# A change to a kernel

A Trainium2 kernel in Tile. Each change is traced through the code before it is run; then its result is given, and at the end why.

## The inputs

From the reference program:

~~~python
kernel_name = 'mk_adaln_d1_jaxref_r8_268de6'
~~~

The reference program's inputs, by name, type and shape:

~~~text
L0_attn_x: float32 [4, 512, 128]
L0_attn_norm_w: float32 [128]
L0_attn_in_w: float32 [512, 128]
L0_attn_in_b: float32 [512]
L0_attn_dwa_k: float32 [256, 1, 4]
L0_attn_dwa_b: float32 [256]
L0_attn_A: float32 [256, 16]
L0_attn_Bm: float32 [16, 256]
L0_attn_sym_k: float32 [256, 1, 9]
L0_attn_sym_b: float32 [256]
L0_attn_pw_w: float32 [256, 256]
L0_attn_pw_b: float32 [256]
L0_attn_ha_w: float32 [128, 256]
L0_attn_ha_b: float32 [128]
L0_attn_hb_w: float32 [128, 256]
L0_attn_hb_b: float32 [128]
L0_attn_fuse_w: float32 [256, 256]
L0_attn_fuse_b: float32 [256]
L0_attn_out_w: float32 [128, 256]
L0_attn_out_b: float32 [128]
L0_ffn_router_w: float32 [160, 128]
L0_ffn_expert_bias: float32 [160]
L0_ffn_w_gate: float32 [160, 64, 128]
L0_ffn_w_down: float32 [160, 128, 64]
L0_ffn_w_gate_shared: float32 [64, 128]
L0_ffn_w_down_shared: float32 [128, 64]
L0_c: float32 [4, 128]
L0_wmod: float32 [128, 768]
~~~

## The kernel

This version passes the check below.

~~~python
from contextlib import ExitStack, nullcontext
import concourse.bass as bass
import concourse.tile as tile
from concourse import mybir
from concourse._compat import with_exitstack
from concourse.bass import ds, ts
from concourse.masks import make_identity
F32 = mybir.dt.float32
BF16 = mybir.dt.bfloat16
I32 = mybir.dt.int32
U32 = mybir.dt.uint32
AF = mybir.ActivationFunctionType
ALU = mybir.AluOpType
AX = mybir.AxisListType
PSUM = bass.MemoryType.PSUM
P = 128
B, L, D = 4, 512, 128
DI, DS, DC = 256, 16, 4
KS = 2 * DC + 1
PAD = KS // 2
E, INTER, TOPK = 160, 64, 8
ROUTED_SCALE = 2.5
BLK = 64
NPAIR = E // 2
NOV = 56
GP = 8
OWN = E * BLK
ROWS = OWN + NOV * P
NGO = NPAIR // GP
NCH, ECH = 4, E // 4
JCH = ECH // 2
NT = L // P
MARK = 2.0**23
VECS = {}
MATS = {}
def _columns(table, widths):
    at = 0
    for name, n in widths:
        table[name] = slice(at, at + n)
        at += n
    return at
NVEC = _columns(
    VECS,
    [
        ("cT", B), ("norm_w", 1), ("in_b", 4), ("dwa_k", 2 * DC), ("dwa_b", 2), ("sym_k", 2 * KS),
        ("sym_b", 2), ("pw_b", 2), ("ha_b", 1), ("hb_b", 1), ("fuse_b", 2),
    ],
)
NMAT = _columns(
    MATS,
    [
        ("out_wT", 2 * D), ("router_wT", E), ("w_gsT", INTER), ("A", 2 * DS), ("BmT", 2 * DS),
        ("in_wT", 2 * DI), ("pw_w", 2 * DI), ("ha_wT", DI), ("hb_wT", DI),
        ("fuse_wT", 2 * DI),
    ],
)
NKEEP = MATS["BmT"].stop
@with_exitstack
def adaln_block(
    ctx: ExitStack, tc: tile.TileContext, x_rows, vecs, wmod, mats, lines, w_gd, w_dsT, w_ov, out_rows
):
    nc = tc.nc
    const = ctx.enter_context(tc.tile_pool(name="const", bufs=1))
    work = ctx.enter_context(tc.tile_pool(name="work", bufs=2))
    moe = ctx.enter_context(tc.tile_pool(name="moe", bufs=2))
    ps_m = [ctx.enter_context(tc.tile_pool(name=f"ps_m{i}", bufs=2, space=PSUM)) for i in range(2)]
    ps_x = ctx.enter_context(tc.tile_pool(name="ps_x", bufs=2, space=PSUM))
    ps_y = ctx.enter_context(tc.tile_pool(name="ps_y", bufs=2, space=PSUM))
    dram = ctx.enter_context(tc.tile_pool(name="dram", bufs=1, space=bass.MemoryType.DRAM))
    def rows_of(t, b):
        return t[ds(b * L, L), :].rearrange("(t p) f -> p t f", t=NT)
    def bank(i, name):
        return ps_m[i % 2].tile([P, 512], F32, tag="a", name=name)
    def tiles(ap):
        return ap.rearrange("p (t f) -> p t f", t=NT)
    def own(b, shape, dtype, tag, name):
        return work.tile(shape, dtype, tag=f"{tag}{b % 2}", name=f"{name}_{b}", bufs=1)
    def resident(g, shape, name):
        return const.tile(shape, F32, tag=f"w{g}", name=name)
    x_sb = [work.tile([P, NT, D], F32, tag="base", name=f"x{b}", bufs=B) for b in range(B)]
    vec = const.tile([P, NVEC], F32, name="vec")
    nc.sync.dma_start(vec, vecs)
    nc.sync.dma_start(x_sb[0], rows_of(x_rows, 0))
    early = resident(NGO - 2, [P, 2 * GP * P], "early")
    zero, silu_t, wmod_sb = early[:, 0 : 4 * D], early[:, ds(4 * D, 4 * D)], early[:, ds(8 * D, 6 * D)]
    nc.scalar.dma_start(wmod_sb, wmod)
    mat0 = resident(NGO - 1, [P, NMAT - NKEEP], "mat0")
    nc.sync.dma_start(mat0, mats[:, ds(NKEEP, NMAT - NKEEP)])
    mat = const.tile([P, NKEEP], F32, name="mat")
    nc.sync.dma_start(mat, mats[:, 0:NKEEP])
    line = own(1, [1, E + D], F32, "low", "line")
    nc.scalar.dma_start(line, lines)
    wds = const.tile([INTER, D], F32, name="wds")
    nc.scalar.dma_start(wds, w_dsT)
    nc.sync.dma_start(x_sb[1], rows_of(x_rows, 1))
    nc.vector.memset(zero, 0.0)
    tables, results = [], []
    for i in range(2):
        t = dram.tile([ROWS, D], F32, tag=f"table{i}", name=f"table{i}")
        tables.append(t)
        t = dram.tile([ROWS, D], F32, tag=f"result{i}", name=f"result{i}")
        results.append(t)
    def clear(i):
        nc.sync.dma_start(
            tables[i].rearrange("(p i r) f -> p i (r f)", p=P, r=4),
            zero.unsqueeze(1).to_broadcast([P, ROWS // P // 4, 4 * D]),
        )
    clear(0)
    for b in range(2, B):
        nc.sync.dma_start(x_sb[b], rows_of(x_rows, b))
    clear(1)
    def v(name, i=0):
        at = VECS[name].start + i
        return vec[:, at : at + 1]
    def m(name):
        at = MATS[name]
        if at.start < NKEEP:
            return mat[:, at]
        return mat0[:, at.start - NKEEP : at.stop - NKEEP]
    ident = const.tile([P, P], F32, name="ident")
    make_identity(nc, ident)
    ones_e = const.tile([P, E], F32, name="ones_e")
    nc.vector.memset(ones_e, 1.0)
    ones = ones_e[0:1, 0:P]
    minus_half = const.tile([P, NT], F32, name="minus_half")
    nc.vector.memset(minus_half, -0.5)
    epsilon = {}
    for eps in (1e-5, 1e-6):
        epsilon[eps] = const.tile([P, 1], F32, tag=f"eps{eps}", name=f"eps{len(epsilon)}")
        nc.vector.memset(epsilon[eps], eps)
    ones16 = const.tile([P, P], BF16, name="ones16")
    nc.vector.memset(ones16, 1.0)
    tri = const.tile([P, P], BF16, name="tri")
    nc.gpsimd.affine_select(
        out=tri, in_=ones16, compare_op=ALU.is_gt, fill=0.0, base=0, pattern=[[1, P]], channel_multiplier=-1
    )
    mark = const.tile([P, P], BF16, name="mark")
    nc.vector.tensor_scalar_mul(mark, ident, MARK)
    i_e = own(1, [P, E], I32, "s", "i_e")
    nc.gpsimd.iota(i_e, pattern=[[1, E]], base=0, channel_multiplier=0)
    i_q = const.tile([P, 1], I32, name="i_q")
    nc.gpsimd.iota(i_q, pattern=[[0, 1]], base=0, channel_multiplier=1)
    key_own = const.tile([P, E], F32, name="key_own")
    nc.vector.tensor_copy(key_own, i_e)
    far = const.tile([P, E], F32, name="far")
    nc.vector.tensor_scalar(far, key_own, -float(BLK), float(OWN - BLK), ALU.mult, ALU.add)
    nc.vector.tensor_scalar_mul(key_own, key_own, 2.0**15 + BLK)
    iota_q = const.tile([P, 1], F32, name="iota_q")
    nc.vector.tensor_copy(iota_q, i_q)
    short = const.tile([1, 2], I32, name="short")
    silu_c = const.tile([P, B], F32, name="silu_c")
    nc.scalar.activation(silu_c, vec[:, VECS["cT"]], AF.Silu)
    silu_t = silu_t.rearrange("p (b c) -> p b c", b=B)
    nc.vector.tensor_copy(silu_t, silu_c.unsqueeze(2).to_broadcast([P, B, P]))
    gb_tok = const.tile([P, B, D], F32, name="gb_tok")
    def away_from_zero(b, g):
        sign = own(b, [P, D], F32, "fm", "sign")
        nc.vector.tensor_scalar(sign, g, 0.0, 2.0, ALU.is_ge, ALU.mult)
        size = own(b, [P, D], F32, "s", "size")
        nc.vector.scalar_tensor_tensor(size, g, -1.0, g, ALU.mult, ALU.max)
        nc.vector.tensor_scalar_max(size, size, 0.25)
        nc.vector.scalar_tensor_tensor(g, sign, -1.0, size, ALU.add, ALU.mult)
    def modulation(b):
        mod = own(b, [P, 5, D], F32, "mod", "mod")
        for i in range(2):
            pm = bank(b, f"pm{b}_{i}")
            nc.tensor.matmul(pm[:, 0 : 3 * D], silu_t[:, b, :], wmod_sb[:, ds(i * 3 * D, 3 * D)], start=True, stop=True)
            n = (3 - i) * D
            nc.scalar.copy(mod[:, ds(3 * i, 3 - i), :].rearrange("p k f -> p (k f)"), pm[:, 0:n])
            if i:
                nc.scalar.copy(gb_tok[:, b, :], pm[:, ds(2 * D, D)])
            nc.vector.tensor_scalar_add(mod[:, 3 * i + 1, :], mod[:, 3 * i + 1, :], 1.0)
            away_from_zero(b, gb_tok[:, b, :] if i else mod[:, 2, :])
        return mod
    def wide(ap):
        return ap.unsqueeze(1).to_broadcast([P, NT, D])
    def inverse_root(early_norm, out, x, scale, eps):
        if early_norm:
            nc.vector.tensor_scalar(out, x, scale, eps, ALU.mult, ALU.add)
            nc.gpsimd.tensor_tensor(out, out, minus_half, ALU.pow)
        else:
            nc.scalar.activation(out, x, AF.Sqrt, bias=epsilon[eps], scale=scale)
            nc.vector.reciprocal(out, out)
    def normed(b, x, name):
        st = own(b, [P, NT, 6], F32, "st", f"st_{name}")
        mv = own(b, [P, NT, 2], F32, "mv", f"mv_{name}")
        with behind(b - 1, "conv") if name == "a" else nullcontext():
            for t in range(NT):
                nc.vector.bn_stats(st[:, t, :], x[:, t, :])
                nc.vector.bn_aggr(mv[:, t, :], st[:, t, :])
        rs = own(b, [P, NT], F32, "rs", f"rs_{name}")
        inverse_root(b == 0 or (b == 1 and name == "a"), rs, mv[:, :, 1], 1.0, 1e-5)
        off = own(b, [P, NT], F32, "off", f"off_{name}")
        nc.vector.scalar_tensor_tensor(off, mv[:, :, 0], -1.0, rs, ALU.mult, ALU.mult)
        u = own(b, [P, NT, D], F32, "u", f"u_{name}")
        for t in range(NT):
            if b == 0 and t % 2 == 0:
                nc.vector.tensor_scalar(
                    u[:, t, :], x[:, t, :], rs[:, t : t + 1], off[:, t : t + 1], ALU.mult, ALU.add
                )
            else:
                nc.scalar.activation(
                    u[:, t, :], x[:, t, :], AF.Identity, bias=off[:, t : t + 1], scale=rs[:, t : t + 1]
                )
        return u
    def keep_warm(n, t):
        pw = ps_x.tile([P, 512], F32, tag="x", name=f"pw_{t.name}")
        for _ in range(n):
            nc.tensor.matmul(pw[:, 0:256], ident, t.rearrange("p t f -> p (t f)")[:, 0:256], start=True, stop=True)
    ready, halves, keep, last = {}, {}, {}, {}
    def behind(b, what):
        return tc.issue_after(last[what, b].ins) if (what, b) in last else nullcontext()
    def behind_first(b, what):
        return behind(0, what) if b == 1 else nullcontext()
    def sequence(b):
        x = x_sb[b]
        with behind(b - 1, "conv"):
            mod = modulation(b)
        u = normed(b, x, "a")
        h = own(b, [P, NT, D], F32, "h", "h")
        nc.vector.tensor_mul(u, u, wide(mod[:, 1, :]))
        last["h", b] = nc.vector.tensor_add(h, u, wide(mod[:, 0, :]))
        if b == 0:
            keep_warm(6, h)
        ssq = own(b, [P, NT], F32, "ssq", "ssq")
        hn = own(b, [P, NT, D], F32, "u", "hn")
        for t in range(NT):
            nc.scalar.activation(hn[:, t, :], h[:, t, :], AF.Square, accum_out=ssq[:, t : t + 1])
        rr = own(b, [P, NT], F32, "rs", "rr")
        inverse_root(b < 2, rr, ssq, 1.0 / D, 1e-6)
        px = bank(b, f"px_h{b}")
        for t in range(NT):
            nc.scalar.activation(hn[:, t, :], h[:, t, :], AF.Copy, scale=rr[:, t : t + 1])
            nc.tensor.transpose(px[:, ts(t, P)], hn[:, t, :], ident)
        hf = own(b, [P, L], F32, "fm", "hf")
        nc.scalar.copy(hf, px)
        yield
        val = own(b, [P, 2, L + 2 * PAD], F32, "val", "val")
        nc.vector.memset(val[:, :, 0:PAD], 0.0)
        nc.vector.memset(val[:, :, PAD + L :], 0.0)
        low = own(b, [P, L], F32, "low", "low")
        nc.vector.memset(low[:, 0:2], 0.0)
        nc.vector.memset(low[:, L - 2 : L], 0.0)
        def spare(pool, tag, name):
            return pool.tile([P, 512], F32, tag=tag, name=name) if b < 2 else bank(b, name)
        def project(ph, o):
            nc.tensor.matmul(ph, in_wn[:, ts(o, P)], hf, start=True, stop=True)
            return ph
        gate = own(b, [P, 2, L], F32, "gate", "gate")
        with behind(b - 1, "out"):
            for c in (1, 0):
                ph = project(bank(b, f"ph{b}_{2 + c}"), 2 + c)
                nc.scalar.activation(val[:, c, PAD : PAD + L], ph, AF.Identity, bias=v("in_b", 2 + c))
        with behind_first(b, "rank"):
            for o in range(2):
                ph = project(spare(ps_x, "x", f"ph{b}_{o}"), o)
                nc.scalar.activation(gate[:, o, :], ph, AF.Sigmoid, bias=v("in_b", o))
        out_bg = own(b, [P, D], F32, "out_bg", "out_bg")
        nc.vector.tensor_mul(out_bg, out_bt, mod[:, 2, :])
        nc.vector.tensor_mul(h, h, wide(mod[:, 2, :]))
        out_wg = own(b, [P, 2, D], F32, "out_wg", "out_wg")
        nc.vector.tensor_mul(out_wg, out_wT, mod[:, 2, :].unsqueeze(1).to_broadcast([P, 2, D]))
        s = own(b, [P, 2, L], F32, "s", "s")
        pu = bank(b, f"pu{b}")
        with behind_first(b, "turned"):
            for c in range(2):
                nc.tensor.matmul(pu, taps[:, c, :], val[:, c, PAD : PAD + L], start=(c == 0), stop=(c == 1))
        for k in range(DC):
            at, to, n = ds(32 * k, 32), max(0, 1 - k), L - abs(k - 1)
            with behind_first(b, "prob"):
                nc.scalar.copy(low[at, to : to + n], pu[at, to + k - 1 : to + k - 1 + n])
        pc = spare(ps_y, "y", f"pc{b}")
        for k in range(KS):
            with behind_first(b, "turned" if k < 3 else "logits0" if k < 5 else "logits1"):
                nc.tensor.matmul(pc, dia[:, k, :], val[:, 0, k : k + L], start=(k == 0), stop=(k == KS - 1))
        with behind_first(b, "h2"):
            nc.vector.tensor_scalar(s[:, 1, :], val[:, 1, 0:L], v("sym_k", KS), v("sym_b", 1), ALU.mult, ALU.add)
        for k in range(1, KS):
            with behind_first(b, "h2" if k < 3 else "slots"):
                last["conv", b] = nc.vector.scalar_tensor_tensor(
                    s[:, 1, :], val[:, 1, k : k + L], v("sym_k", KS + k), s[:, 1, :], ALU.mult, ALU.add
                )
        nc.scalar.activation(s[:, 1, :], s[:, 1, :], AF.Silu)
        last["silu", b] = nc.scalar.activation(s[:, 0, :], pc, AF.Silu, bias=v("sym_b", 0))
        nc.vector.tensor_add(h, h, x)
        nc.vector.tensor_add(h, h, wide(out_bg))
        for o in range(2):
            py = bank(b, f"py{b}_{o}")
            nc.tensor.matmul(py, w_low[:, ts(o, P)], low, start=True, stop=False)
            for c in (1, 0):
                nc.tensor.matmul(py, w_sym[:, c, ts(o, P)], s[:, c, :], start=False, stop=(c == 0))
            nc.vector.scalar_tensor_tensor(
                gate[:, o, :], py, bias_y[:, o : o + 1], gate[:, o, :], ALU.add, ALU.mult
            )
        po = tiles(bank(b, f"po{b}"))
        for t in range(NT):
            for c in range(2):
                last["out", b] = nc.tensor.matmul(
                    po[:, t, :], gate[:, c, ts(t, P)], out_wg[:, c, :], start=(c == 0), stop=(c == 1)
                )
        yield
        x1 = x
        nc.vector.tensor_add(x1, po, h)
        if b == 0:
            keep_warm(6, x1)
        u = normed(b, x1, "f")
        px = bank(b, f"px_g{b}")
        for t in range(NT):
            last["turned", b] = nc.tensor.transpose(px[:, ts(t, P)], u[:, t, :], ident)
        h2f = own(b, [P, L], F32, "fm", "h2f")
        shift, scale = mod_f[:, b : b + 1], mod_f[:, B + b : B + b + 1]
        if b == 0:
            nc.vector.tensor_scalar(h2f[:, 0 : L // 2], px[:, 0 : L // 2], scale, shift, ALU.mult, ALU.add)
            nc.scalar.activation(h2f[:, L // 2 :], px[:, L // 2 :], AF.Identity, bias=shift, scale=scale)
        else:
            nc.scalar.activation(h2f, px, AF.Identity, bias=shift, scale=scale)
        prob = own(b, [P, NT, E], F32, "s", "prob")
        for half in range(2):
            pl = bank(b, f"pl{b}_{half}")
            for i in range(2):
                t = 2 * half + i
                for part in range(3):
                    nc.tensor.matmul(
                        pl[:, ts(i, E)], ones16[0:1, :], bias_r[:, part, :], start=(part == 0), stop=False
                    )
                last[f"logits{half}", b] = nc.tensor.matmul(
                    pl[:, ts(i, E)], h2f[:, ts(t, P)], m("router_wT"), start=False, stop=True
                )
            last["prob", b] = nc.scalar.activation(
                prob[:, ds(2 * half, 2), :], pl[:, 0 : 2 * E].rearrange("p (i e) -> p i e", i=2), AF.Sigmoid
            )
        top = own(b, [P, NT, TOPK], F32, "top", "top")
        repl = own(b, [P, NT, E], F32, "gate", "repl")
        chosen = own(b, [P, NT, E], BF16, "out_wg", "chosen")
        for half in range(2):
            for t in (2 * half, 2 * half + 1):
                nc.vector.max(out=top[:, t, :], in_=prob[:, t, :])
                nc.vector.match_replace(
                    out=repl[:, t, :], in_to_replace=top[:, t, :], in_values=prob[:, t, :], imm_value=-1.0
                )
            at = ds(2 * half, 2)
            nc.vector.tensor_scalar(chosen[:, at, :], repl[:, at, :], 0.0, None, ALU.is_lt)
        h2 = own(b, [P, NT, D], F32, "h2", "h2")
        nc.vector.tensor_mul(u, u, wide(mod[:, 4, :]))
        last["h2", b] = nc.vector.tensor_add(h2, u, wide(mod[:, 3, :]))
        pn = bank(b, f"pn{b}")
        for t in range(NT):
            nc.tensor.matmul(pn[:, 0:E], ones16, chosen[:, t, :], start=(t == 0), stop=(t == NT - 1))
        n = pn[:, 0:E]
        counts = own(b, [P, 3, E], F32, "low", "counts")
        new, cum, away = counts[:, 0, :].bitcast(I32), counts[:, 1, :], counts[:, 2, :]
        if b % 2 == 0:
            nc.vector.tensor_single_scalar(new, n, P - 1.0 - BLK, ALU.add)
        else:
            was = halves[b // 2]
            nc.vector.scalar_tensor_tensor(new, n, P - 1.0 - BLK, was["cap"], ALU.add, ALU.subtract)
        nc.vector.tensor_single_scalar(new, new, 7, ALU.logical_shift_right)
        nc.vector.tensor_tensor_scan(
            cum, ones_e, new, 0.0 if b % 2 == 0 else was["cum"][:, E - 1 : E], ALU.mult, ALU.add
        )
        nc.vector.tensor_sub(away, cum, new)
        if b % 2:
            nc.vector.tensor_sub(away, away, was["new"])
        nc.vector.scalar_tensor_tensor(away, away, float(P), far, ALU.mult, ALU.add)
        if b % 2:
            nc.vector.tensor_sub(away, away, was["moved"])
        key_at = key_own if b % 2 == 0 else was["key"]
        keys = own(b, [P, NT, TOPK], F32, "keys", "keys")
        k2 = own(b, [P, 2, 2, E], F32, "val", "k2")
        for half in range(2):
            pr = spare(ps_y, "y", f"pr{b}_{half}")
            for i in range(2):
                t = 2 * half + i
                for q in range(t + 1):
                    nc.tensor.matmul(
                        pr[:, ts(i, E)], tri if q == t else ones16, chosen[:, q, :],
                        start=(q == 0), stop=False,
                    )
                last["rank", b] = nc.tensor.matmul(pr[:, ts(i, E)], mark, chosen[:, t, :], start=False, stop=True)
            rank = pr[:, 0 : 2 * E].rearrange("p (i e) -> p i e", i=2)
            k1 = k2[:, half, :, :]
            def both(ap):
                return ap.unsqueeze(1).to_broadcast([P, 2, E])
            if b % 2 == 0:
                nc.vector.scalar_tensor_tensor(k1, rank, MARK + BLK, both(away), ALU.is_ge, ALU.mult)
            else:
                nc.vector.scalar_tensor_tensor(k1, rank, -MARK - BLK, both(was["cap"]), ALU.add, ALU.is_ge)
                nc.vector.tensor_mul(k1, k1, both(away))
            nc.vector.tensor_add(k1, k1, rank)
            nc.vector.tensor_add(k1, k1, both(key_at))
            for i in range(2):
                nc.vector.max(out=keys[:, 2 * half + i, :], in_=k1[:, i, :])
        ikey = own(b, [P, NT, TOPK], I32, "ikey", "ikey")
        nc.vector.tensor_copy(ikey, keys)
        slot_in = own(b, [P, NT, TOPK], U32, "slot_in", "slot_in")
        last["slots", b] = nc.vector.tensor_single_scalar(slot_in, ikey.bitcast(U32), 0x7FFF, ALU.bitwise_and)
        for t in range(NT):
            for k in range(TOPK):
                ins = nc.gpsimd.indirect_dma_start(
                    out=tables[b // 2], out_offset=bass.IndirectOffsetOnAxis(ap=slot_in[:, t, k : k + 1], axis=0),
                    in_=h2[:, t, :], in_offset=None, bounds_check=ROWS - 1, oob_is_err=False,
                ).ins
                tc.declare_no_dep(ins, group=f"dispatch{b // 2}", reason="different rows")
                tc.add_to_no_dep_group(f"dispatch{b // 2}", ins)
        with behind(b, "slots"):
            if b % 2 == 0:
                newf = own(b, [P, E], F32, "newf", "newf")
                nc.vector.tensor_copy(newf, new)
                moved = own(b, [P, E], F32, "moved", "moved")
                nc.vector.scalar_tensor_tensor(moved, newf, 1.0, away, ALU.is_ge, ALU.mult)
                cap = own(b, [P, E], F32, "cap", "cap")
                nc.vector.scalar_tensor_tensor(cap, newf, float(P), n, ALU.mult, ALU.subtract)
                key1 = own(b, [P, E], F32, "key1", "key1")
                nc.vector.tensor_add(key1, key_own, moved)
                nc.vector.tensor_add(key1, key1, n)
                halves[b // 2] = {"cap": cap, "cum": cum, "new": newf, "moved": moved, "key": key1}
            else:
                junk = own(b, [NOV, E], F32, "val", "junk")
                eo = own(b, [NOV, 2], F32, "eo", "eo")
                for i, c in enumerate((was["cum"], cum)):
                    nc.vector.scalar_tensor_tensor(
                        junk, c[0:NOV, :], iota_q[0:NOV], ones_e[0:NOV, :], ALU.is_le, ALU.mult,
                        accum_out=eo[:, i : i + 1],
                    )
                nc.vector.scalar_tensor_tensor(eo[:, 0:1], eo[:, 0:1], float(E), eo[:, 0:1], ALU.is_lt, ALU.mult)
                nc.vector.tensor_add(eo[:, 0:1], eo[:, 0:1], eo[:, 1:2])
                peo = bank(b, f"peo{b}")
                nc.tensor.matmul(peo[0:1, 0:NOV], eo[:, 0:1], ident[0:NOV, 0:NOV], start=True, stop=True)
                eo_row = work.tile([1, NOV], I32, tag="eo_row", name=f"eo_row{b}", bufs=2)
                nc.vector.tensor_scalar_min(eo_row, peo[0:1, 0:NOV], float(E - 1))
                nc.vector.tensor_single_scalar(
                    short[:, b // 2 : b // 2 + 1], cum[0:1, E - 1 : E], float(NOV), ALU.is_gt
                )
                halves[b // 2]["eo_row"] = eo_row
        yield
        with behind(b + 1, "conv"):
            row = work.tile([P, NT, TOPK], U32, tag="row", name=f"row{b}", bufs=B)
            nc.vector.tensor_scalar_min(row, slot_in, ROWS - 1.0)
            bits = own(b, [P, 3, NT, TOPK], U32, "bits", "bits")
            nc.vector.tensor_scalar(bits[:, 0], row, 7, 7, ALU.logical_shift_right, ALU.bitwise_and)
            nc.vector.tensor_scalar(bits[:, 1], row, 7, 6, ALU.bitwise_and, ALU.logical_shift_left)
            nc.vector.tensor_scalar(bits[:, 2], row, 0x40, 3, ALU.bitwise_and, ALU.logical_shift_left)
            nc.vector.tensor_single_scalar(row, row, 0xFC38, ALU.bitwise_and)
            for i in range(3):
                nc.vector.tensor_tensor(row, row, bits[:, i], ALU.bitwise_or)
            ek = own(b, [P, NT, TOPK], I32, "ek", "ek")
            nc.vector.tensor_scalar(ek, ikey, 15, 0xFF, ALU.logical_shift_right, ALU.bitwise_and)
            idx = own(b, [P, NT, TOPK], U32, "idx", "idx")
            for t in range(NT):
                nc.vector.max_index(out=idx[:, t, :], in_max=top[:, t, :], in_values=prob[:, t, :])
            hit = own(b, [P, NT, TOPK, TOPK], F32, "val", "hit")
            def square(ap, axis):
                return ap.unsqueeze(axis).to_broadcast([P, NT, TOPK, TOPK])
            nc.vector.tensor_tensor(hit, square(ek, 3), square(idx, 2), ALU.is_equal)
            nc.vector.tensor_mul(hit, hit, square(top, 2))
            wk = work.tile([P, NT, TOPK], F32, tag="wk", name=f"wk{b}", bufs=B)
            nc.vector.tensor_reduce(wk, hit, AX.X, ALU.add)
            tot = own(b, [P, NT], F32, "tot", "tot")
            nc.vector.tensor_reduce(tot, top, AX.X, ALU.add)
            nc.vector.tensor_scalar_add(tot, tot, 1e-9)
            nc.vector.reciprocal(tot, tot)
            nc.vector.tensor_scalar_mul(tot, tot, ROUTED_SCALE)
            nc.vector.tensor_mul(wk, wk, tot.unsqueeze(2).to_broadcast([P, NT, TOPK]))
        ph = bank(b, f"phs{b}")
        nc.tensor.matmul(ph[0:INTER, :], m("w_gsT"), h2f, start=True, stop=True)
        hs = own(b, [INTER, L], F32, "u", "hs")
        nc.scalar.activation(hs, ph[0:INTER, :], AF.Silu)
        pt = tiles(bank(b, f"psh{b}"))
        for t in range(NT):
            nc.tensor.matmul(pt[:, t, :], hs[:, ts(t, P)], wds, start=True, stop=True)
        shared = own(b, [P, NT, D], F32, "h", "shared")
        with behind(b + 1, "conv"):
            nc.vector.tensor_mul(shared, pt, wide(gb_tok[:, b, :]))
            nc.vector.tensor_add(x1, x1, shared)
        for name, t in (("h2", h2f), ("prob", prob)):
            kept = dram.tile(list(t.shape), F32, tag=f"{name}_kept{b}", name=f"{name}_kept{b}")
            with behind(b + 1, "silu"):
                nc.scalar.dma_start(kept, t)
            keep[name, b] = kept
        ready[b] = (row, wk, x1)
        yield
    def weights(g):
        w = resident(g, [P, GP, 2, P], f"w_g{g}")
        nc.sync.dma_start(w, w_gd[g, :, :].rearrange("p (j k i) -> p j k i", j=GP, k=2))
        return w
    def experts(s):
        table, result, eo_row = tables[s], results[s], halves[s]["eo_row"]
        def rows(t, g):
            return t[ds(g * GP * P, GP * P), :].rearrange("(p j) f -> p j f", j=GP)
        def turned(g):
            xg = moe.tile([P, GP, D], F32, tag="xg", name=f"xg{s}_{g}")
            nc.sync.dma_start(xg, rows(table, g))
            xs = moe.tile([P, GP, P], F32, tag="xs", name=f"xs{s}_{g}")
            for half in range(2):
                px = tiles(bank(0, f"px{s}_{g}_{half}"))
                for c in range(4):
                    nc.tensor.transpose(px[:, c, :], xg[:, 4 * half + c, :], ident)
                (nc.scalar.copy if s else nc.vector.tensor_copy)(xs[:, ds(4 * half, 4), :], px)
            return xs
        def outputs(g):
            if s and g % 2:
                return [tiles(bank(1, f"py{s}_{g}_{k}")) for k in range(2)]
            return [ps_y.tile([P, 4, D], F32, tag="y", name=f"py{s}_{g}_{k}") for k in range(2)]
        def store_rows(g, at, py):
            yg = moe.tile([P, GP, D], F32, tag="yg", name=f"yg{s}_{g}")
            nc.scalar.copy(at(yg, 0), py[0])
            (nc.scalar.copy if s else nc.vector.tensor_copy)(at(yg, 1), py[1])
            nc.scalar.dma_start(rows(result, g), yg)
        def own_blocks(g):
            w = w_pairs[g]
            xs = turned(g)
            ph = ps_x.tile([P, GP, BLK], F32, tag="x", name=f"ph{s}_{g}")
            for j in range(GP):
                for r in range(2):
                    nc.tensor.matmul(
                        ph[ds((r ^ (j & 1)) * INTER, INTER), j, :], w[:, j, 0, ds(r * INTER, INTER)],
                        xs[:, :, ds(16 * j + 8 * r, 8)], start=True, stop=True,
                    )
            h = moe.tile([P, GP, BLK], F32, tag="ho", name=f"h{s}_{g}")
            nc.scalar.activation(h, ph, AF.Silu)
            py = outputs(g)
            for j in range(GP):
                for r in range(2):
                    at = ds((r ^ (j & 1)) * INTER, INTER)
                    nc.tensor.matmul(
                        py[j & 1][ds(r * BLK, BLK), j // 2, :], h[at, j, :], w[at, j, 1, :], start=True, stop=True
                    )
            store_rows(g, lambda t, k: t[:, k::2, :], py)
        def overflow_blocks(g):
            ow = moe.tile([P, 4, 2, D + INTER], F32, tag="ow", name=f"ow{s}_{g}", bufs=2)
            with tc.manual_schedule(engines={mybir.EngineType.SP}):
                _, es = nc.values_load_multi_w_load_instructions(
                    eo_row[0:1, ts(g, GP)], engines=(mybir.EngineType.SP,), min_val=0, max_val=E - 1,
                    skip_runtime_bounds_check_because="a count of experts, at most E - 1 by a min",
                )
                for q in range(GP):
                    r, c = q // 4, q % 4
                    nc.sync.dma_start(
                        ow[:, c, r, :],
                        w_ov[ds(es[q], 1), :, ds(r * D, D + INTER)].rearrange("e p k -> p (e k)"),
                    )
            g += NGO
            xs = turned(g)
            ph = ps_x.tile([P, 4, P], F32, tag="x", name=f"ph{s}_{g}")
            for c in range(4):
                for r in range(2):
                    nc.tensor.matmul(
                        ph[ds(r * INTER, INTER), c, :], ow[:, c, r, ds((1 - r) * D, INTER)],
                        xs[:, :, ts(4 * r + c, 16)].rearrange("f i (k q) -> f k i q", k=2), start=True, stop=True,
                    )
            h = moe.tile([P, 4, P], F32, tag="ho", name=f"h{s}_{g}")
            nc.scalar.activation(h, ph, AF.Silu)
            py = outputs(g)
            for c in range(4):
                for r in range(2):
                    at = ds(r * INTER, INTER)
                    nc.tensor.matmul(py[r][:, c, :], h[at, c, :], ow[at, c, r, ds(r * INTER, D)], start=True, stop=True)
            store_rows(g, lambda t, r: t[:, ds(4 * r, 4), :], py)
        for g in range(NGO):
            own_blocks(g)
            if g >= NGO - NOV // GP:
                overflow_blocks(g - NGO + NOV // GP)
    def combine(b):
        slot, wk, base = ready[b]
        out_sb = own(b, [P, NT, D], F32, "u" if b < 2 else "h", "out_sb")
        for t in range(NT):
            yk = own(t, [P, TOPK, D], F32, "s" if t < 2 else "gate", f"yk{b}_{t}")
            for k in range(TOPK):
                nc.gpsimd.indirect_dma_start(
                    out=yk[:, k, :], out_offset=None, in_=results[b // 2],
                    in_offset=bass.IndirectOffsetOnAxis(ap=slot[:, t, k : k + 1], axis=0),
                )
            acc = out_sb[:, t, :]
            nc.vector.tensor_scalar_mul(acc, yk[:, 0, :], wk[:, t, 0:1])
            for k in range(1, TOPK):
                nc.vector.scalar_tensor_tensor(acc, yk[:, k, :], wk[:, t, k : k + 1], acc, ALU.mult, ALU.add)
            nc.vector.tensor_mul(acc, acc, gb_tok[:, b, :])
            nc.vector.tensor_add(acc, acc, base[:, t, :])
        return out_sb
    def dense(b):
        h2f = own(0, [P, L], F32, "fm", f"h2_d{b}")
        prob = own(0, [P, NT, E], F32, "val", f"prob_d{b}")
        for name, t in (("h2", h2f), ("prob", prob)):
            nc.sync.dma_start(t, keep[name, b])
        comb = own(1, [P, NT, E], F32, "val", f"comb_d{b}")
        tot = own(0, [P, NT], F32, "tot", f"tot_d{b}")
        for t in range(NT):
            top = own(0, [P, TOPK], F32, "top", f"top_d{b}_{t}")
            nc.vector.max(out=top, in_=prob[:, t, :])
            nc.vector.match_replace(
                out=comb[:, t, :], in_to_replace=top, in_values=prob[:, t, :], imm_value=-1.0
            )
            nc.vector.tensor_reduce(tot[:, t : t + 1], top, AX.X, ALU.add)
        nc.vector.scalar_tensor_tensor(comb, comb, 0.0, prob, ALU.is_lt, ALU.mult)
        nc.vector.tensor_scalar_add(tot, tot, 1e-9)
        nc.vector.reciprocal(tot, tot)
        nc.vector.tensor_scalar_mul(tot, tot, ROUTED_SCALE)
        nc.vector.tensor_mul(comb, comb, tot.unsqueeze(2).to_broadcast([P, NT, E]))
        parts = own(0, [P, NT, NCH, 3, ECH], BF16, "s", f"parts_d{b}")
        comb4 = comb.rearrange("p t (c e) -> p t c e", c=NCH)
        for part in range(3):
            nc.vector.tensor_copy(parts[:, :, :, part, :], comb4)
            if part < 2:
                nc.vector.tensor_sub(comb4, comb4, parts[:, :, :, part, :])
        combT = own(0, [3 * ECH, NCH, L], BF16, "gate", f"combT_d{b}")
        for c in range(NCH):
            pt = ps_m[0].tile([P, L], BF16, tag="a", name=f"pt_d{b}_{c}")
            for t in range(NT):
                nc.tensor.transpose(
                    pt[0 : 3 * ECH, ts(t, P)], parts[:, t, c, :, :].rearrange("p k e -> p (k e)"), ident16
                )
            nc.vector.tensor_copy(combT[:, c, :], pt[0 : 3 * ECH, :])
        acc = ps_x.tile([P, 512], F32, tag="x", name=f"acc_d{b}")
        for j in range(NPAIR):
            w = w_pairs[j // GP]
            ph = bank(1, f"ph_d{b}_{j}")
            for r in range(2):
                at = ds((r ^ (j & 1)) * INTER, INTER)
                nc.tensor.matmul(ph[at, :], w[:, j % GP, 0, ds(r * INTER, INTER)], h2f, start=True, stop=True)
            pb = ps_y.tile([P, 512], F32, tag="y", name=f"pb_d{b}_{j}")
            nc.tensor.matmul(pb, sel[:, j % JCH, :], combT[:, j // JCH, :], start=True, stop=True)
            hs = moe.tile([P, L], F32, tag="xs", name=f"hs_d{b}_{j}")
            nc.scalar.activation(hs, ph, AF.Silu)
            nc.vector.tensor_mul(hs, hs, pb)
            nc.tensor.matmul(acc, w[:, j % GP, 1, :], hs, start=(j == 0), stop=(j == NPAIR - 1))
        res = own(0, [P, L], F32, "u", f"res_d{b}")
        nc.vector.tensor_copy(res, acc)
        pt = tiles(bank(0, f"pr_d{b}"))
        for t in range(NT):
            nc.tensor.transpose(pt[:, t, :], res[:, ts(t, P)], ident)
        out_sb = own(0, [P, NT, D], F32, "h", f"out_d{b}")
        nc.vector.tensor_mul(out_sb, pt, wide(gb_tok[:, b, :]))
        nc.vector.tensor_add(out_sb, out_sb, ready[b][2])
        nc.sync.dma_start(rows_of(out_rows, b), out_sb)
    parts = [sequence(b) for b in range(B)]
    w_pairs = [weights(g) for g in range(NGO - 2)]
    next(parts[0])
    pm = bank(1, "pm_f")
    for i in range(2):
        nc.tensor.matmul(pm[:, ds(i * B, B)], wmod_sb[:, ds((3 + i) * D, D)], silu_c, start=True, stop=True)
    mod_f = const.tile([P, 2 * B], F32, name="mod_f")
    nc.vector.tensor_copy(mod_f, pm[:, 0 : 2 * B])
    nc.vector.tensor_scalar_add(mod_f[:, B:], mod_f[:, B:], 1.0)
    BmT = m("BmT").rearrange("p (c s) -> p c s", c=2)
    A = m("A").rearrange("p (c s) -> p c s", c=2)
    pw_w = m("pw_w").rearrange("p (c d) -> p c d", c=2)
    ha_wT = m("ha_wT").rearrange("p (c f) -> p c f", c=2)
    hb_wT = m("hb_wT").rearrange("p (c f) -> p c f", c=2)
    fuse_wT = m("fuse_wT").rearrange("p (c o) -> p c o", c=2)
    out_wT = m("out_wT").rearrange("p (c o) -> p c o", c=2)
    bias_r = const.tile([1, 3, E], BF16, name="bias_r")
    for part in range(3):
        nc.vector.tensor_copy(bias_r[:, part, :], line[:, 0:E])
        if part < 2:
            nc.vector.tensor_sub(line[:, 0:E], line[:, 0:E], bias_r[:, part, :])
    pf = bank(1, "pf0")
    nc.tensor.matmul(pf[:, 0:D], ones, line[:, E : E + D], start=True, stop=True)
    out_bt = const.tile([P, D], F32, name="out_bt")
    nc.vector.tensor_copy(out_bt, pf[:, 0:D])
    in_wn = const.tile([P, 2 * DI], F32, name="in_wn")
    nc.vector.tensor_scalar_mul(in_wn, m("in_wT"), v("norm_w"))
    taps = const.tile([P, 2, P], F32, name="taps")
    nc.vector.memset(taps, 0.0)
    for c in range(2):
        for k in range(DC):
            nc.vector.tensor_scalar_mul(taps[:, c, ds(32 * k, DS)], A[:, c, :], v("dwa_k", c * DC + k))
    dia = const.tile([P, KS, P], F32, name="dia")
    for k in range(KS):
        nc.vector.tensor_scalar_mul(dia[:, k, :], ident, v("sym_k", k))
    with behind(0, "h"):
        pf = bank(1, "pf")
        for c in range(2):
            nc.tensor.matmul(pf[:, 0:DS], ha_wT[:, c, :], BmT[:, c, :], start=(c == 0), stop=(c == 1))
        g1 = own(1, [P, DC, 32], F32, "h", "g1")
        nc.vector.memset(g1, 0.0)
        nc.vector.tensor_copy(g1[:, :, 0:DS], pf[:, 0:DS].unsqueeze(1).to_broadcast([P, DC, DS]))
        pf = bank(1, "pf2")
        for c in range(2):
            nc.tensor.matmul(pf[:, 0:DI], hb_wT[:, c, :], pw_w[:, c, :], start=(c == 0), stop=(c == 1))
        hpw = own(1, [P, DI], F32, "gate", "hpw")
        nc.vector.tensor_copy(hpw, pf[:, 0:DI])
        pf = bank(1, "pf3")
        for c in range(2):
            nc.tensor.matmul(pf[:, 0:1], hb_wT[:, c, :], v("pw_b", c), start=(c == 0), stop=(c == 1))
        bias_b = const.tile([P, 1], F32, name="bias_b")
        nc.vector.tensor_add(bias_b, pf[:, 0:1], v("hb_b"))
        pf = bank(1, "pf4")
        nc.tensor.matmul(pf[:, 0:DI], g1.rearrange("p k s -> p (k s)"), fuse_wT[:, 0, :], start=True, stop=True)
        w_low = const.tile([P, DI], F32, name="w_low")
        nc.vector.tensor_copy(w_low, pf[:, 0:DI])
        w_sym = const.tile([P, 2, DI], F32, name="w_sym")
        for c in range(2):
            pf = bank(1, f"pf5_{c}")
            nc.tensor.matmul(pf[:, 0:DI], hpw[:, ts(c, P)], fuse_wT[:, 1, :], start=True, stop=True)
            nc.vector.tensor_copy(w_sym[:, c, :], pf[:, 0:DI])
        pf = bank(1, "pf7")
        for c in range(2):
            nc.tensor.matmul(pf[0:DS, 0:1], A[:, c, :], v("dwa_b", c), start=(c == 0), stop=(c == 1))
        bias_l = const.tile([DS, 1], F32, name="bias_l")
        nc.vector.tensor_copy(bias_l, pf[0:DS, 0:1])
        bias_y = const.tile([P, 2], F32, name="bias_y")
        for c in range(2):
            pf = bank(1, f"pf6_{c}")
            nc.tensor.matmul(pf[:, 0:1], fuse_wT[:, 0, ts(c, P)], v("ha_b"), start=True, stop=False)
            nc.tensor.matmul(pf[:, 0:1], w_low[0:DS, ts(c, P)], bias_l, start=False, stop=False)
            nc.tensor.matmul(pf[:, 0:1], fuse_wT[:, 1, ts(c, P)], bias_b, start=False, stop=True)
            nc.vector.tensor_add(bias_y[:, c : c + 1], pf[:, 0:1], v("fuse_b", c))
    for b in range(B):
        if b:
            next(parts[b])
        next(parts[b])
        if b:
            next(parts[b - 1])
        next(parts[b])
    next(parts[B - 1])
    w_pairs += [weights(g) for g in (NGO - 2, NGO - 1)]
    experts(0)
    outs = [combine(b) for b in range(2)]
    experts(1)
    outs += [combine(b) for b in range(2, B)]
    for b in range(B):
        nc.sync.dma_start(rows_of(out_rows, b), outs[b])
    flags = [nc.values_load(short[0:1, s : s + 1], min_val=0, max_val=1) for s in range(2)]
    with tc.If(flags[0] + flags[1] > 0):
        ident16 = own(1, [P, P], BF16, "u", "ident16")
        nc.vector.tensor_copy(ident16, ident)
        sel = moe.tile([3 * ECH, JCH, P], BF16, tag="ow", name="sel", bufs=2)
        nc.gpsimd.memset(sel, 0.0)
        sel4 = sel.rearrange("p (j k) (e r) -> p j k e r", k=2, e=2)
        for part in range(3):
            for odd in range(2):
                at = sel4[:, :, odd, :, :]
                nc.gpsimd.affine_select(
                    out=at, in_=at, compare_op=ALU.not_equal, fill=1.0, base=-part * ECH - 3 * odd,
                    pattern=[[-4, JCH // 2], [1 if odd else -1, 2], [0, INTER]], channel_multiplier=1,
                )
        for b in range(B):
            dense(b)
def kernel(**inputs):
    import numpy as np
    import concourse.bacc as bacc
    from concourse.bass_utils import run_bass_kernel_spmd
    a = {k[3:].removeprefix("attn_").removeprefix("ffn_"): np.asarray(v) for k, v in inputs.items()}
    def col(v, n):
        return v.reshape(n, P, -1).transpose(1, 0, 2).reshape(P, -1)
    vec = {
        "cT": a["c"].T, "norm_w": col(a["norm_w"], 1), "in_b": col(a["in_b"], 4),
        "dwa_k": col(a["dwa_k"], 2), "dwa_b": col(a["dwa_b"], 2), "sym_k": col(a["sym_k"], 2),
        "sym_b": col(a["sym_b"], 2), "pw_b": col(a["pw_b"], 2), "ha_b": col(a["ha_b"], 1),
        "hb_b": col(a["hb_b"], 1), "fuse_b": col(a["fuse_b"], 2),
    }
    mats = {
        "in_wT": a["in_w"].T, "A": col(a["A"], 2), "BmT": col(a["Bm"].T, 2), "pw_w": col(a["pw_w"], 2),
        "ha_wT": col(a["ha_w"].T, 2), "hb_wT": col(a["hb_w"].T, 2), "fuse_wT": col(a["fuse_w"].T, 2),
        "out_wT": col(a["out_w"].T, 2), "router_wT": a["router_w"].T, "w_gsT": a["w_gate_shared"].T,
    }
    w_g, w_d = a["w_gate"].transpose(0, 2, 1), a["w_down"].transpose(0, 2, 1)
    w_gd = np.stack([w_g.reshape(NPAIR, 2, D, INTER).transpose(0, 2, 1, 3).reshape(NPAIR, P, P),
                     w_d.reshape(NPAIR, P, D)], axis=2)
    w_gd[1::2, :, 1, :] = w_gd[1::2, :, 1, :].reshape(-1, 2, INTER, D)[:, ::-1].reshape(-1, P, D)
    w_d2 = np.tile(w_d, (1, 2, 1))
    arrays = {
        "x": a["x"].reshape(B * L, D),
        "vecs": np.concatenate([vec[k] for k in VECS], axis=1),
        "wmod": a["wmod"],
        "mats": np.concatenate([mats[k] for k in MATS], axis=1),
        "lines": np.concatenate([a["expert_bias"], a["out_b"]])[None, :],
        "w_gd": w_gd.reshape(NGO, GP, P, 2 * P).transpose(0, 2, 1, 3).reshape(NGO, P, GP * 2 * P),
        "w_dsT": a["w_down_shared"].T,
        "w_ov": np.concatenate([w_d2, w_g, w_d2], axis=2),
    }
    arrays = {f"in_{k}": np.ascontiguousarray(v) for k, v in arrays.items()}
    nc = bacc.Bacc("TRN2", target_bir_lowering=False, num_devices=1)
    args = [
        nc.dram_tensor(k, v.shape, mybir.dt.from_np(v.dtype), kind="ExternalInput").ap()
        for k, v in arrays.items()
    ]
    args.append(nc.dram_tensor("out", (B * L, D), F32, kind="ExternalOutput").ap())
    with tile.TileContext(nc, schedule_with_timeline_sim=True) as tc:
        adaln_block(tc, *args)
    r = run_bass_kernel_spmd(nc, [arrays], core_ids=[0])
    return np.asarray(r.results[0]["out"]).reshape(B, L, D)
~~~

## The check

Each version is built for the chip and then run in the instruction-level simulator with its race detector on. The run must end, and the outputs must be finite and agree with the reference within bounds. A version can fail by a data race, a semaphore race, a deadlock, NaN or inf, wrong values, a read of memory that it has not written, or a refusal by the build. The simulator fills memory that was never written with NaN and refuses most reads of bytes that still belong to an earlier tile. Tile gives a tile its slot at its first write; tiles of one tag take their slots in the order in which the code first writes them, while other ready work may be reordered; a deadlock over slots is found when the kernel is built.

## Change 1, to the kernel above

~~~diff
--- before.py
+++ after.py
@@ -273,10 +273,10 @@
         for k in range(KS):
             with behind_first(b, "turned" if k < 3 else "logits0" if k < 5 else "logits1"):
                 nc.tensor.matmul(pc, dia[:, k, :], val[:, 0, k : k + L], start=(k == 0), stop=(k == KS - 1))
-        with behind_first(b, "h2"):
+        with behind(b - 1, "h2"):
             nc.vector.tensor_scalar(s[:, 1, :], val[:, 1, 0:L], v("sym_k", KS), v("sym_b", 1), ALU.mult, ALU.add)
         for k in range(1, KS):
-            with behind_first(b, "h2" if k < 3 else "slots"):
+            with behind(b - 1, "h2" if k < 3 else "slots"):
                 last["conv", b] = nc.vector.scalar_tensor_tensor(
                     s[:, 1, :], val[:, 1, k : k + L], v("sym_k", KS + k), s[:, 1, :], ALU.mult, ALU.add
                 )
@@ -286,7 +286,8 @@
         nc.vector.tensor_add(h, h, wide(out_bg))
         for o in range(2):
             py = bank(b, f"py{b}_{o}")
-            nc.tensor.matmul(py, w_low[:, ts(o, P)], low, start=True, stop=False)
+            with behind_first(b, "rank"):
+                nc.tensor.matmul(py, w_low[:, ts(o, P)], low, start=True, stop=False)
             for c in (1, 0):
                 nc.tensor.matmul(py, w_sym[:, c, ts(o, P)], s[:, c, :], start=False, stop=(c == 0))
             nc.vector.scalar_tensor_tensor(
@@ -347,8 +348,9 @@
         for t in range(NT):
             nc.tensor.matmul(pn[:, 0:E], ones16, chosen[:, t, :], start=(t == 0), stop=(t == NT - 1))
         n = pn[:, 0:E]
-        counts = own(b, [P, 3, E], F32, "low", "counts")
-        new, cum, away = counts[:, 0, :].bitcast(I32), counts[:, 1, :], counts[:, 2, :]
+        ranks = own(b, [P, 6, E], F32, "val", "ranks")
+        new, away = ranks[:, 4, :].bitcast(I32), ranks[:, 5 - b % 2, :]
+        cum = ranks[:, 5, :] if b % 2 else own(b, [P, E], F32, "cum", "cum")
         if b % 2 == 0:
             nc.vector.tensor_single_scalar(new, n, P - 1.0 - BLK, ALU.add)
         else:
@@ -366,7 +368,7 @@
             nc.vector.tensor_sub(away, away, was["moved"])
         key_at = key_own if b % 2 == 0 else was["key"]
         keys = own(b, [P, NT, TOPK], F32, "keys", "keys")
-        k2 = own(b, [P, 2, 2, E], F32, "val", "k2")
+        k2 = ranks[:, 0:4, :].rearrange("p (h i) e -> p h i e", h=2)
         for half in range(2):
             pr = spare(ps_y, "y", f"pr{b}_{half}")
             for i in range(2):
@@ -415,7 +417,7 @@
                 nc.vector.tensor_add(key1, key1, n)
                 halves[b // 2] = {"cap": cap, "cum": cum, "new": newf, "moved": moved, "key": key1}
             else:
-                junk = own(b, [NOV, E], F32, "val", "junk")
+                junk = ranks[0:NOV, 0, :]
                 eo = own(b, [NOV, 2], F32, "eo", "eo")
                 for i, c in enumerate((was["cum"], cum)):
                     nc.vector.scalar_tensor_tensor(
@@ -436,7 +438,7 @@
         with behind(b + 1, "conv"):
             row = work.tile([P, NT, TOPK], U32, tag="row", name=f"row{b}", bufs=B)
             nc.vector.tensor_scalar_min(row, slot_in, ROWS - 1.0)
-            bits = own(b, [P, 3, NT, TOPK], U32, "bits", "bits")
+            bits = work.tile([P, 3, NT, TOPK], U32, tag="bits", name=f"bits{b}", bufs=1)
             nc.vector.tensor_scalar(bits[:, 0], row, 7, 7, ALU.logical_shift_right, ALU.bitwise_and)
             nc.vector.tensor_scalar(bits[:, 1], row, 7, 6, ALU.bitwise_and, ALU.logical_shift_left)
             nc.vector.tensor_scalar(bits[:, 2], row, 0x40, 3, ALU.bitwise_and, ALU.logical_shift_left)
@@ -462,7 +464,8 @@
             nc.vector.tensor_scalar_mul(tot, tot, ROUTED_SCALE)
             nc.vector.tensor_mul(wk, wk, tot.unsqueeze(2).to_broadcast([P, NT, TOPK]))
         ph = bank(b, f"phs{b}")
-        nc.tensor.matmul(ph[0:INTER, :], m("w_gsT"), h2f, start=True, stop=True)
+        with behind(b, "rank"):
+            nc.tensor.matmul(ph[0:INTER, :], m("w_gsT"), h2f, start=True, stop=True)
         hs = own(b, [INTER, L], F32, "u", "hs")
         nc.scalar.activation(hs, ph[0:INTER, :], AF.Silu)
         pt = tiles(bank(b, f"psh{b}"))
~~~

### Trace

1. The hunks in order.
- Conv: the tensor_scalar and eight taps (VectorE, tile `s`) move from `behind_first` to `behind(b - 1, "h2"/"slots")`.
- `py`: the `w_low` matmul (TensorE, ps_m bank) goes under `behind_first(b, "rank")`.
- `counts` (tag low) becomes `ranks` [P, 6, 160], tag val; `new` is row 4, `away` row `5 - b % 2`, `cum` row 5 for odd b, or a new tile with tag cum0 for even b.
- `k2` becomes rows 0:4 of `ranks`.
- `junk` becomes `ranks[0:NOV, 0, :]`.
- `bits` moves from tags bits0/bits1 to one tag, bufs=1.
- The `phs` matmul goes under `behind(b, "rank")`.

2. Could a conv edge name something traced later? The driver traces part 2 and part 3 of b=0, then for b≥1: part 1(b), part 2(b), part 4(b-1), part 3(b). For b=0 the key ("h2", -1) is absent, so nullcontext applies. For b=1 the old edges remain. For b=2, `last["h2", 1]` and `last["slots", 1]` were set in part 3(1), before part 2(2). For b=3 the targets come from part 3(2). Every edge points backwards, VectorE to VectorE.

3. Does the edge close a loop with `behind(b + 1, "conv")`? Part 4(1) waits for conv 2, which waits for slots 1. slots 1 needs `keys`, `pr1_*` in ps_y and `chosen`, all from part 3(1) or before. Nothing in part 3(1) needs part 4(1). For b=3, conv 3 waits for slots 2, and part 4(2) waits for conv 3. The chain only goes forward.

4. TensorE edges. For b=1, `w_low` follows `last["rank", 0]`, traced in part 3(0). rank 0 uses pr0_* in ps_y, first written before `pc1`, so no b=1 PSUM tile stands before it. The following w_sym matmuls with start=False write the same `py` tile, and tile dependencies keep them after the start=True matmul. The Trainium skill's PSUM page says matmuls land in issue order. `phs{b}` waits for rank b, from part 3(b), before part 4(b). Its bank order is unchanged. No cycle.

5. Row indices, even b (b=0): new = 4, away = 5, cum is its own tile. The scan writes cum and reads row 4. `tensor_sub(away, cum, new)` writes row 5. k1 at half 0 uses rows 0-1, at half 1 rows 2-3; both read row 5 and write neither 4 nor 5. Afterwards `newf` copies row 4 and `moved` reads row 5, both intact.

6. Odd b (b=1): new = 4, away = 5 - 1 = 4, cum = 5. Does `away` destroy a live `new`? The scan has already read row 4 and written row 5. `tensor_sub(away, cum, new)` reads int32 and writes fp32 at the same 4-byte element. VectorE `tensor_tensor` with 4-byte data runs at one element per cycle with matched addresses, so an element is read before it is replaced. Later lines use `was["new"]`, which is `newf` of the even half; the odd branch never names `new` again. The alias is harmless.

7. `junk` for odd b covers row 0, partitions 0-55. Row 0 was k2[:, 0, 0, :], last read by `nc.vector.max` for t=0. The write comes later on a tracked tile, so the write-after-read is ordered. Its inputs are `was["cum"]` (cum0) and row 5, disjoint from row 0. `short` reads row 5, element 159, intact.

8. First reads of unwritten bytes: row 4 is written from `n` before the shift. cum is written whole by the scan. Each k1 half is written by scalar_tensor_tensor before its add. away is written whole. No NaN source appears.

9. Slot order in tag val0 before `dense`: val0, ranks0, hit0, val2, ranks2, hit2. The readers of ranks0 all lie in part 3(0), since `halves` keeps newf, moved, cap, key1 and the separate cum. Could cum0 be held past its next writer? cum_0 is read in part 3(1); cum_2 is first written in part 3(2), after it. In tag val1, ranks1 has its last reads in part 3(1), before hit1 in part 4(1), and val3 comes later still. The old low0 tenancy only gets shorter.

10. `bits`, one slot: the three writes and the three `bitwise_or` reads sit together in part 4(b); part 4(1) is traced after part 4(0). Each reuse waits for the previous reads, all earlier in the code, so no tile is held across.

11. SBUF space per partition, rounded to 32 bytes. Const: ten w tags 81920; mat 2176, vec 192, wds and ident 1024, the small and bf16 masks, ones_e, key_own, far, gb_tok 2048, bias_r 960, in_wn 2048, taps 1024, dia 4608, w_low 1024, w_sym 2048 and the rest: 102624 in all. Moe: xg, xs, yg 24576, ho 4096, ow 12288: 40960.

12. Work before the change: x 8192; each parity 28352 (val 4160, s 4096, gate 4096, mod 2560, low, fm, u, h, h2 2048 each, out_wg 1280, bits 384 and smaller ones), twice 56704; newf, moved, cap, key1 2560; eo 32; eo_row 448; row and wk 1024: 68960. The total is 212544 against about 208 KiB. `ranks` takes 3840, under val's 4160, so that tag does not grow. cum0 adds 640 and the lost bits tag frees 384: 212800, which leaves next to nothing. It fits, narrowly.

13. Operand legality: `ranks[:, 0:4, :]` splits (h i) into 2 by 2 with plain strides; k1 is [P, 2, 160], as before. `junk` is [56, 160] starting at partition 0, like its inputs. All SBUF inputs start in quadrant 0. VectorE still reads one PSUM tensor per instruction (`n` or `rank`).

14. Weighing: the edges point backwards, the values keep their rows, and the slots are freed in code order. The riskiest new access is `away` over `new` in row 4 for odd b, closed by the scan's earlier read and by `was["new"]` being `newf`. The remaining doubt is the narrow space margin. The forecast is that the version passes.

Verdict before the run: it passes the check (chance of passing: 87 in 100).

### Result

The version passed the check. It also gave the right result on a Trainium2 chip.

## Why change 1 passed

A near version deadlocked:

~~~text
DeadlockException: Deadlock detected!
Tile w_g8_1846 (needed by I-1847, InstDMACopy from kernel.py::487) is waiting for a slot of tag 'w8' of pool 'const' (bufs=1); all of that tag's slots are held by early_85.
Tile junk_1_994 (needed by I-996, InstTensorScalarPtr from kernel.py::423) is waiting for a slot of tag 'val1' of pool 'work' (bufs=1); all of that tag's slots are held by ranks_1_857.
Tile pr2_1_1277 (needed by I-1278, InstMatmult from kernel.py::377) is waiting for a slot of tag 'a' of pool 'ps_m0' (bufs=2); all of that tag's slots are held by pn2_1253, pr2_0_1266.
[cut]
~~~

From that version to this one:

~~~diff
--- before.py
+++ after.py
@@ -418,5 +418,5 @@
                 halves[b // 2] = {"cap": cap, "cum": cum, "new": newf, "moved": moved, "key": key1}
             else:
-                junk = own(b, [NOV, E], F32, "val", "junk")
+                junk = ranks[0:NOV, 0, :]
                 eo = own(b, [NOV, 2], F32, "eo", "eo")
                 for i, c in enumerate((was["cum"], cum)):
~~~

The place where it could most easily have broken is the odd half's `junk`. The new `ranks` tile sits in tag `val1` with bufs=1, and its row 5 is `cum`. The two `junk` instructions loop over `(was["cum"], cum)`: the second reads row 5, and `short` reads it again afterwards.

The near version wrote `junk = own(b, [NOV, E], F32, "val", "junk")`. Its first write needs the `val1` slot, which `ranks_1` gives back only after its last read. One of those reads is in the loop that writes `junk`, so the two wait on each other. The message names this: `junk_1_994` waits for tag `val1`, "held by ranks_1_857". The waits on `w8` and `ps_m0` are likely downstream.

This version writes `junk = ranks[0:NOV, 0, :]`, which asks for no slot. Row 0 was last read by `nc.vector.max` for t=0, and rows 0 and 5 are disjoint.

In the kernel before the change `junk` also had tag `val`, but `cum` lay in `counts`, tag `low`, so no reader of `k2` remained once `keys` was done. The rule comes from the check's slot text, the code and the message.

The trace in hindsight. Steps 7 and 9 together decide it: `junk` is a view with row 0 free, and `ranks1` is last read in part 3(1), before `hit1`. The trace never set the slot question for `junk` itself; step 7 treated it as a matter of bytes, and step 14 ranked `away` over `new` as the riskiest access instead of the `val1` tenancy. The recount gives 102624 + 40960 + 68960 = 212544, then plus 640 minus 384 = 212800, leaving next to nothing below about 208 KiB. The build's success settles the space doubt and the forward-only edges. The right chip result agrees with step 6's reading of `away` written over `new`.

To carry over. When a change packs a long-lived value such as `cum` into a one-slot tag, check every later tile of that tag for a first write that comes before, or in the same instruction as, the packed tile's last read.
